# A change to a kernel

A Trainium2 kernel in Tile. Each change is traced through the code before it is run; then its result is given, and at the end why.

## The inputs

From the reference program:

~~~python
kernel_name = 'mk_gnn_resnorm_d1_gnn_r8_5393a1'
~~~

The reference program's inputs, by name, type and shape:

~~~text
x: float32 [6250, 128]
src: int32 [206250]
dst: int32 [206250]
edge_attr_32: float32 [206250, 32]
edge_attr_32_n2: float32 [206250, 32]
edge_weight: float32 [206250]
L0_gnn_rad_W1: float32 [32, 128]
L0_gnn_rad_b1: float32 [128]
L0_gnn_rad_W2: float32 [128, 128]
L0_gnn_rad_b2: float32 [128]
L0_gnn_sph_W1: float32 [32, 128]
L0_gnn_sph_b1: float32 [128]
L0_gnn_sph_W2: float32 [128, 128]
L0_gnn_sph_b2: float32 [128]
L0_gnn_Wq: float32 [128, 128]
L0_gnn_Wk: float32 [128, 128]
L0_gnn_Wv: float32 [128, 128]
~~~

## The kernel

This version passes the check below.

~~~python
import math
from contextlib import ExitStack
import numpy as np
import concourse.bass as bass
import concourse.tile as tile
from concourse import mybir
from concourse.bass import ds
from concourse.masks import make_identity
from concourse._compat import with_exitstack
F32 = mybir.dt.float32
BF16 = mybir.dt.bfloat16
U8 = mybir.dt.uint8
I32 = mybir.dt.int32
AF = mybir.ActivationFunctionType
OP = mybir.AluOpType
AX = mybir.AxisListType
PSUM = bass.MemoryType.PSUM
DRAM = bass.MemoryType.DRAM
SP = mybir.EngineType.SP
WAIT = mybir.DependencyInfo(mybir.DependencyClass.Sync, mybir.DependencyReason.DATA)
P = 128
N = 6250
D = 128
HEADS = 8
HD = D // HEADS
R = 32
E = 206250
GT = 16
QT = 4
NQ = GT // QT
NG = math.ceil(E / (P * GT))
NT = NG * GT
EG = P * GT
EQ = P * QT
QUADS = math.ceil(E / EQ)
NB = math.ceil(N / P)
NBC = 7
ROWS = (NB + 1) * P
W = 32
LB = 4
XQ = 10
RING = 16
CHECK = 20
XL = 3
NEIGHBORS = 16.0
EPS = 1e-5
SCALE = 1.0 / (math.sqrt(HD) * NEIGHBORS)
@with_exitstack
def gnn_kernel(ctx, tc, x, src, dst, weight, edges, rad_W1, rad_b1, rad_W2, rad_b2,
               sph_W1, sph_b1, sph_W2, sph_b2, Wq, Wk, Wv, out):
    nc = tc.nc
    const = ctx.enter_context(tc.tile_pool(name="const", bufs=1))
    dram = ctx.enter_context(tc.tile_pool(name="dram", bufs=1, space=DRAM))
    kv_tab = dram.tile([NB * P, 2 * D], F32, name="kv_tab")
    rel_lin = dram.tile([NT, P], BF16, name="rel_lin")
    acc = dram.tile([ROWS, D], F32, name="acc")
    wkv = const.tile([P, 2 * D], F32, name="wkv")
    wq = const.tile([P, D], F32, name="wq")
    dst_i = const.tile([P, NT], I32, name="dst_i")
    src_i = const.tile([P, NT], I32, name="src_i")
    src_x = const.tile([P, math.ceil(XQ / NQ) * GT], I32, name="src_x")
    scale = const.tile([P, NT], F32, name="scale")
    w1 = const.tile([P, D], F32, name="w1")
    w2 = const.tile([P, 2, D], F32, name="w2")
    b1 = const.tile([P, 2], F32, name="b1")
    b2 = const.tile([P, 2], F32, name="b2")
    bsum = const.tile([P, 1], F32, name="bsum")
    brow = const.tile([3, QT, D], BF16, name="brow")
    onesb = const.tile([3, P], BF16, name="onesb")
    ident = const.tile([P, P], F32, name="ident")
    col = const.tile([P, P], F32, name="col")
    row = const.tile([P, 1], F32, name="row")
    roww = const.tile([P, 1], F32, name="roww")
    ones = const.tile([P, P], F32, name="ones")
    eps = const.tile([P, 1], F32, name="eps")
    rel = const.tile([P, NT], F32, name="rel")
    gb_i = const.tile([1, NG], I32, name="gb_i")
    off = const.tile([P, NG, NQ], F32, name="off")
    rowq = const.tile([P, NG], F32, name="rowq")
    rowp = const.tile([P, NG], F32, name="rowp")
    gb = const.tile([P, NG], F32, name="gb")
    step = const.tile([P, NG - 1], F32, name="step")
    ends = const.tile([P, 8], F32, name="ends")
    general = const.tile([1, 1], I32, name="general")
    gp = ctx.enter_context(tc.tile_pool(name="group", bufs=2))
    ep = ctx.enter_context(tc.tile_pool(name="edge", bufs=2))
    aux = ctx.enter_context(tc.tile_pool(name="aux", bufs=1, space=PSUM))
    side = aux.tile([P, QT * P], F32, name="side")
    colp, rowwp = side[:, :P], side[:, P:P + 1]
    alphas = side[:, 2 * P:2 * P + QT * HEADS].rearrange("p (t h) -> p t h", h=HEADS)
    def quad_of(name, bufs, width=D):
        return ep.tile([P, QT, width], F32, name=name, bufs=bufs)
    def gather(o, table, index):
        return nc.gpsimd.indirect_dma_start(
            out=o, out_offset=None, in_=table,
            in_offset=bass.IndirectOffsetOnAxis(ap=index, axis=0))
    order = [g * NQ + j for g in range(NG) for j in (0, 2, 1, 3) if g * NQ + j < QUADS]
    r_of = {}
    feats_of, relb_of, act_of, kv_of, hot_of, hotT_of, x_of, q_of, msg_of = ({} for _ in range(9))
    po_of, part_of, to_of, tot_of, xT_of, y0_of, kq_of, pick_of, pq_of, pw_of = ({} for _ in range(10))
    def gathers(q, marks=()):
        kv = quad_of("kv", RING, 2 * D)
        for t in range(QT):
            o = gather(kv[:, t, :], kv_tab, src_i[:, q * QT + t:q * QT + t + 1])
            if marks:
                tc.add_manual_dep(o.ins, marks[t].ins.name, WAIT, reason="no gather ahead of TensorE")
        kv_of[q] = kv
    def load_feats(g, mark=None):
        feats_of[g] = gp.tile([P, EG // 2], F32, name="feats")
        o = nc.sync.dma_start(feats_of[g], edges[g])
        if mark is not None:
            tc.add_manual_dep(o.ins, mark.ins.name, WAIT, reason="one signal of TensorE a quad")
    def quads_in(g):
        return min(NQ, QUADS - g * NQ)
    def load_rel(g):
        relb_of[g] = gp.tile([P, EQ], BF16, name="relb")
        r = rel_lin[g * GT:(g + 1) * GT, :].rearrange("(j t) e -> j (t e)", j=NQ)
        nc.sync.dma_start(relb_of[g], r[:, None, :].to_broadcast([NQ, W, EQ]))
    def rows_from(table, at):
        return table.bitcast(U8).rearrange("n b -> (n b)")[ds(at, P * D * 4)].rearrange(
            "(p b) -> p b", p=P)
    def load_x(g, mark=None):
        r_of[g] = nc.values_load(gb_i[:1, g:g + 1], engines=(SP,), min_val=0, max_val=(N - P) * D * 4,
                                 skip_runtime_bounds_check_because="the table is clamped to it")
        x_of[g] = gp.tile([P, D], F32, name="x", bufs=XL + 4)
        o = nc.sync.dma_start(x_of[g].bitcast(U8), rows_from(x, r_of[g]))
        if mark is not None:
            tc.add_manual_dep(o.ins, mark.ins.name, WAIT, reason="one signal of TensorE a quad")
    manual = ctx.enter_context(ExitStack())
    manual.enter_context(tc.manual_schedule())
    nc.sync.dma_start(src_x, src[:, :math.ceil(XQ / NQ) * GT])
    nc.scalar.dma_start(wkv[:, :D], Wk)
    nc.scalar.dma_start(wkv[:, D:], Wv)
    nc.scalar.dma_start(wq, Wq)
    make_identity(nc, ident)
    nc.gpsimd.iota(col, pattern=[[1, P]], base=0, channel_multiplier=0,
                   allow_small_or_imprecise_dtypes=True)
    nc.gpsimd.iota(row, pattern=[[1, 1]], base=0, channel_multiplier=1,
                   allow_small_or_imprecise_dtypes=True)
    nc.vector.memset(ones, 1.0)
    nc.vector.memset(eps, EPS)
    nc.vector.memset(ends, 0.0)
    nc.vector.memset(onesb, 1.0)
    with tc.tile_pool(name="nodes", bufs=1) as nodes, \
            tc.tile_pool(name="nodes_ps", bufs=2, space=PSUM) as nps:
        chunks = [(c, min(QT, NB - c)) for c in range(0, NB, QT)]
        quads_x = order[:XQ]
        xs_of = {}
        smalls = []
        for i, (w, b, bb) in enumerate(((rad_W2, rad_b1, rad_b2), (sph_W2, sph_b1, sph_b2))):
            smalls += [(w2[:, i, :], w), (b1[:, i:i + 1], b[:, None]), (b2[:, i:i + 1], bb[:, None])]
        for i, w in enumerate((rad_W1, sph_W1, rad_W1, sph_W1)):
            smalls.append((w1[i * R:(i + 1) * R, :], w))
        def load_nodes(k):
            c, n = chunks[k]
            xs = ep.tile([P, EQ], F32, name="act", bufs=8).rearrange("p (t d) -> p t d", d=D)
            xs_of[k] = xs
            full = min(n, N // P - c)
            if full > 0:
                nc.sync.dma_start(xs[:, :full, :],
                                  x[c * P:(c + full) * P, :].rearrange("(p n) d -> p n d", p=P))
            if full < n:
                nc.vector.memset(xs[:, full, :], 0.0)
                nc.sync.dma_start(xs[:N - (c + full) * P, full, :], x[(c + full) * P:, :])
        def gather_x(q):
            xs_of[q, "x"] = xs = quad_of("msg", XQ)
            for t in range(QT):
                gather(xs[:, t, :], x, src_x[:, q * QT + t:q * QT + t + 1])
        def turn(k, n):
            pt = nps.tile([P, QT, P], F32, name="pt", bufs=3)
            for i in range(n):
                nc.tensor.transpose(pt[:, i, :], xs_of[k][:, i, :], ident)
            xT_of[k] = nodes.tile([P, QT, P], F32, name="xT", bufs=4)
            nc.scalar.activation(xT_of[k][:, :n, :], pt[:, :n, :], AF.Copy)
        def k_and_v(k, n):
            kvs = quad_of("kv", RING, 2 * D)
            for h in range(0, n, 2):
                m = min(2, n - h)
                pk = nps.tile([P, 2, 2 * D], F32, name="pk", bufs=3)
                for i in range(m):
                    nc.tensor.matmul(pk[:, i, :], xT_of[k][:, h + i, :], wkv, start=True, stop=True)
                nc.vector.tensor_copy(kvs[:, h:h + m, :], pk[:, :m, :])
            return kvs
        def store(k, kvs):
            c, n = chunks[k]
            nc.sync.dma_start(kv_tab[c * P:(c + n) * P, :].rearrange("(p n) d -> p n d", p=P),
                              kvs[:, :n, :])
        qb = nodes.tile([P, NG, NQ], F32, name="qb")
        relT = nodes.tile([P, math.ceil(NT / P), P], BF16, name="relT")
        df = nodes.tile([1, NG * NQ], F32, name="df")
        b_in = nodes.tile([3, 2, D], F32, name="b_in")
        b_left = nodes.tile([3, D], F32, name="b_left")
        b_part = nodes.tile([3, D], BF16, name="b_part")
        b_all = nodes.tile([3, D], F32, name="b_all")
        b_row = nodes.tile([3, 3], F32, name="b_row")
        for i, b in enumerate((rad_b2, sph_b2)):
            smalls.append((b_in[:, i, :], b[None, :].to_broadcast([3, D])))
        def bias_rows():
            nc.vector.tensor_tensor(b_left, b_in[:, 0, :], b_in[:, 1, :], op=OP.add)
            for i in range(3):
                nc.vector.tensor_copy(b_part, b_left)
                nc.vector.tensor_scalar(b_row[:, i:i + 1], row[:3], float(i), None, op0=OP.is_equal)
                if i == 0:
                    nc.vector.tensor_scalar(b_all, b_part, b_row[:, 0:1], None, op0=OP.mult)
                else:
                    nc.vector.scalar_tensor_tensor(b_all, b_part, b_row[:, i:i + 1], b_all,
                                                   op0=OP.mult, op1=OP.add)
                if i < 2:
                    nc.vector.tensor_tensor(b_left, b_left, b_part, op=OP.subtract)
            nc.vector.tensor_copy(brow, b_all[:, None, :].to_broadcast([3, QT, D]))
        def firsts():
            nc.vector.tensor_copy(df, dst_i[:1, ::QT])
        def starts():
            pq = nps.tile([P, NG * NQ], F32, name="pb", bufs=1)
            nc.tensor.matmul(pq, ones[:1, :], df, start=True, stop=True)
            nc.vector.tensor_scalar(qb.rearrange("p g j -> p (g j)"), pq, float(N - W), 0.0,
                                    op0=OP.min, op1=OP.max)
        def receivers(part):
            g = slice(part * NG // 4, (part + 1) * NG // 4)
            t = slice(g.start * GT, g.stop * GT)
            relv = rel[:, t].rearrange("p (g j t) -> p g j t", j=NQ, t=QT)
            nc.vector.tensor_copy(rel[:, t], dst_i[:, t])
            nc.vector.tensor_tensor(
                relv, relv, qb[:, g, :, None].to_broadcast([P, g.stop - g.start, NQ, QT]),
                op=OP.subtract)
        def tables():
            nc.vector.tensor_scalar(gb, qb[:, :, 0], float(N - P), None, op0=OP.min)
            nc.vector.tensor_scalar(gb_i, gb[:1], float(D * 4), None, op0=OP.mult)
            load_x(0)
            for j in range(NQ):
                b = slice(j * W, (j + 1) * W)
                nc.vector.tensor_scalar(roww[b, :], row[b, :], float(j * W), None, op0=OP.subtract)
                nc.vector.tensor_tensor(rowq[b], qb[b, :, j], gb[b], op=OP.subtract)
            nc.vector.tensor_scalar(rowq, rowq, roww, None, op0=OP.add)
            nc.vector.tensor_tensor(off, gb[:, :, None].to_broadcast([P, NG, NQ]), qb, op=OP.subtract)
            nc.vector.tensor_scalar(off, off, row, None, op0=OP.add)
            nc.vector.tensor_copy(rowwp, roww)
            nc.vector.tensor_copy(colp, col)
        def steps():
            nc.vector.tensor_tensor(step, gb[:, 1:], gb[:, :NG - 1], op=OP.subtract)
            nc.vector.tensor_scalar(rowp[:, 1:], step, -1.0, row, op0=OP.mult, op1=OP.add)
            nc.vector.memset(rowp[:, :1], -1.0)
        def turn_rel(t):
            n = min(P, NT - t)
            pt = nps.tile([P, QT, P], F32, name="pt", bufs=3)
            nc.tensor.transpose(pt[:n, 0, :], rel[:, t:t + n], ident)
            nc.scalar.activation(relT[:n, t // P, :], pt[:n, 0, :], AF.Copy)
        def store_rel(a, b):
            for i, n in ((slice(a, min(b, NT // P)), P), (slice(NT // P, b), NT % P)):
                if i.start < i.stop:
                    t = slice(i.start * P, i.start * P + (i.stop - i.start) * n)
                    nc.sync.dma_start(rel_lin[t, :].rearrange("(n p) e -> p n e", p=n), relT[:n, i, :])
        def first_rel():
            turn_rel(0)
            store_rel(0, 1)
            load_rel(0)
        AHEAD = RING - 2
        beside = {3: [firsts], 4: [starts], 5: [lambda: receivers(0)], 6: [tables],
                  7: [first_rel], 10: [lambda: load_feats(0)], 11: [steps]}
        for part in range(1, 4):
            beside.setdefault(7 + part, []).append(lambda part=part: receivers(part))
        for q in quads_x:
            gather_x(q)
        warm = nps.tile([P, NG * NQ], F32, name="pb", bufs=1)
        for _ in range(12):
            nc.tensor.transpose(warm[:, :P], ident, ident)
        for k in range(8):
            load_nodes(k)
            if k == 5:
                nc.sync.dma_start(dst_i, dst)
        work = [(k, n) for k, (c, n) in enumerate(chunks)] + [((q, "x"), QT) for q in quads_x]
        turn(*work[0])
        turn(*work[1])
        for i, (k, n) in enumerate(work):
            if i + 2 < len(work):
                turn(*work[i + 2])
            kvs = k_and_v(k, n)
            for o, w in smalls[i:i + 1]:
                nc.scalar.dma_start(o, w)
            if i >= len(chunks):
                kv_of[k[0]] = kvs
                continue
            store(k, kvs)
            if k + 8 < len(chunks):
                load_nodes(k + 8)
            if k == 4:
                nc.sync.dma_start(src_i, src)
            for f in beside.get(k, []):
                f()
            if i == len(chunks) - 1:
                nc.sync.dma_start(scale, weight)
        for q in order[XQ:AHEAD]:
            gathers(q)
        nc.vector.tensor_tensor(bsum, b2[:, 0:1], b2[:, 1:2], op=OP.add)
        bias_rows()
        for t in range(P, NT, P):
            turn_rel(t)
        store_rel(1, math.ceil(NT / P))
        nc.vector.tensor_scalar(scale, scale, SCALE, None, op0=OP.mult)
    with tc.tile_pool(name="ps", bufs=1, space=PSUM) as pp:
        def pick(g):
            n = quads_in(g)
            pick_of[g] = gp.tile([P, NQ, W], F32, name="pick")
            nc.vector.tensor_tensor(
                pick_of[g][:, :n, :], colp[:, None, :W].to_broadcast([P, n, W]),
                off[:, g, :n, None].to_broadcast([P, n, W]), op=OP.is_equal)
        def turn_q(g):
            n = quads_in(g)
            pt = pp.tile([P, EQ], F32, name="pq", bufs=2)
            o = nc.tensor.matmul(pt[:, :n * W], x_of[g], pick_of[g][:, :n, :], start=True, stop=True)
            for m in made:
                tc.declare_no_dep(o.ins, m.ins, reason="VectorE has read it")
            xT_of[g] = gp.tile([P, P], F32, name="xT")
            return lambda: nc.scalar.activation(xT_of[g][:, :n * W], pt[:, :n * W], AF.Copy)
        def make_q(g):
            n = quads_in(g) * W
            pt = pp.tile([P, EQ], F32, name="pq", bufs=2)
            nc.tensor.matmul(pt[:n, :D], xT_of[g][:, :n], wq, start=True, stop=True)
            q_of[g] = gp.tile([P, D], F32, name="q")
            return lambda: nc.scalar.activation(q_of[g][:n, :], pt[:n, :D], AF.Copy)
        def one_hots_T(g):
            hotT_of[g] = gp.tile([P, EQ], F32, name="hotT")
            nc.vector.tensor_tensor(hotT_of[g], relb_of[g], rowwp.to_broadcast([P, EQ]),
                                    op=OP.is_equal)
        def one_hots(g):
            hot_of[g] = gp.tile([P, GT, W], F32, name="hot", bufs=3)
            nc.vector.tensor_tensor(
                hot_of[g], rel[:, g * GT:(g + 1) * GT, None].to_broadcast([P, GT, W]),
                colp[:, None, :W].to_broadcast([P, GT, W]), op=OP.is_equal)
        def hidden_of(q, i):
            g, j = divmod(q, NQ)
            r0, c0 = 2 * R * (j // 2) + i * R, EQ * (j % 2)
            act_of[q, i] = pp.tile([P, EQ], F32, name="ph", bufs=2)
            return nc.tensor.matmul(act_of[q, i], w1[r0:r0 + R, :],
                                    feats_of[g][r0:r0 + R, c0:c0 + EQ], start=True, stop=True)
        made = []
        def q_at_edges(q):
            g, j = divmod(q, NQ)
            b = slice(j * W, (j + 1) * W)
            pq_of[q] = pp.tile([P, EQ], F32, name="pq", bufs=2).rearrange("p (t d) -> p t d", d=D)
            made.clear()
            for t in range(QT):
                o = nc.tensor.matmul(pq_of[q][:, t, :], hotT_of[g][b, t * P:(t + 1) * P],
                                     q_of[g][b, :], start=True, stop=True)
                made.append(o)
            return o
        def after(o, mark):
            tc.add_manual_dep(o.ins, mark.ins.name, WAIT, reason="one signal of TensorE a quad")
        def first_layers(q):
            return [hidden_of(q, i) for i in range(2)][-1]
        def silus(q, mark):
            for i in range(2):
                act = ep.tile([P, EQ], F32, name="act", bufs=8)
                o = nc.scalar.activation(act, act_of[q, i], AF.Silu, bias=b1[:, i:i + 1])
                if i == 0:
                    after(o, mark)
                act_of[q, i] = act
        def weigh(q):
            pw = pp.tile([P, EQ], F32, name="pw", bufs=2)
            nc.tensor.matmul(pw, onesb, brow.rearrange("p t d -> p (t d)"), start=True, stop=False)
            pw = pw_of[q] = pw.rearrange("p (t d) -> p t d", d=D)
            for t in range(QT):
                for i in range(2):
                    o = nc.tensor.matmul(pw[:, t, :], act_of[q, i][:, t * P:(t + 1) * P], w2[:, i, :],
                                         start=False, stop=(t == QT - 1 and i == 1))
            return o
        def multiply(q, mark=None):
            kq_of[q] = quad_of("kq", 3)
            o = nc.vector.tensor_tensor(kq_of[q], pq_of[q], kv_of[q][:, :, :D], op=OP.mult)
            if mark is not None:
                after(o, mark)
        def scores(q, t=slice(0, QT)):
            n = t.stop - t.start
            m = kq_of[q][:, t, :]
            nc.vector.tensor_tensor(m, pw_of[q][:, t, :], m, op=OP.mult)
            alpha = alphas[:, t, :]
            nc.vector.tensor_reduce(alpha, m.rearrange("p t (h e) -> p t h e", e=HD), AX.X, OP.add)
            nc.vector.tensor_tensor(
                alpha, alpha,
                scale[:, q * QT + t.start:q * QT + t.stop, None].to_broadcast([P, n, HEADS]),
                op=OP.mult)
            return alpha
        def messages(q, alpha, t=slice(0, QT)):
            if t.start == 0:
                msg_of[q] = quad_of("msg", XQ)
            nc.vector.tensor_tensor(
                msg_of[q][:, t, :].rearrange("p t (h e) -> p t h e", e=HD),
                kv_of[q][:, t, D:].rearrange("p t (h e) -> p t h e", e=HD),
                alpha[:, :, :, None].to_broadcast([P, t.stop - t.start, HEADS, HD]), op=OP.mult)
        def sum_quads(g, t, j=None):
            if g not in po_of:
                po_of[g] = pp.tile([P, D], F32, name="po")
            for j in range(NQ) if j is None else (j,):
                o = nc.tensor.matmul(po_of[g][j * W:(j + 1) * W, :], hot_of[g][:, j * QT + t, :],
                                     msg_of[g * NQ + j][:, t, :], start=(t == 0), stop=(t == QT - 1))
            return o
        def wide_one_hots(q):
            t = slice(q * QT, (q + 1) * QT)
            d = gp.tile([P, QT], F32, name="d", bufs=NQ)
            nc.vector.tensor_copy(d, dst_i[:, t])
            nc.vector.tensor_scalar(d, d, gb[:, q // NQ:q // NQ + 1], None, op0=OP.subtract)
            hot_of[q, "wide"] = ep.tile([P, EQ], F32, name="act", bufs=8).rearrange(
                "p (t r) -> p t r", r=P)
            nc.vector.tensor_tensor(hot_of[q, "wide"], d[:, :, None].to_broadcast([P, QT, P]),
                                    colp[:, None, :].to_broadcast([P, QT, P]), op=OP.is_equal)
        def sum_wide(q, t, start=False, stop=False):
            nc.tensor.matmul(po_of[q // NQ], hot_of[q, "wide"][:, t, :], msg_of[q][:, t, :],
                             start=start, stop=stop)
        def place(g):
            to = to_of[g] = gp.tile([P, 2, P], F32, name="to")
            if g < NG - 1:
                nc.vector.tensor_scalar(to[:, 0, :], colp, rowq[:, g:g + 1], None, op0=OP.is_equal)
            nc.vector.tensor_scalar(to[:, 1, :], colp, rowp[:, g:g + 1], None, op0=OP.is_equal)
        def part_sums(g):
            n = quads_in(g) * W
            part_of[g] = gp.tile([P, D], F32, name="part")
            nc.scalar.activation(part_of[g][:n, :], po_of[g][:n, :], AF.Copy)
        def sum_group(g):
            n, part, to = quads_in(g) * W, part_of[g], to_of[g]
            ph = pp.tile([P, EQ], F32, name="pq", bufs=2)
            nc.tensor.matmul(ph[:, :D], to[:n, 0, :], part[:n, :], start=True, stop=(g == 0))
            if g:
                nc.tensor.matmul(ph[:, :D], to[:, 1, :], tot_of[g - 1], start=False, stop=True)
            tot_of[g] = gp.tile([P, D], F32, name="tot")
            return lambda: nc.scalar.activation(tot_of[g], ph[:, :D], AF.Copy)
        def statistics(g):
            first = g // LB * LB if g < NG - 3 else g
            if g == first:
                y0_of[g] = (gp.tile([P, LB, D], F32, name="y0"), gp.tile([P, LB, 2], F32, name="mv"))
            y0, mv = y0_of[first]
            k = g - first + 1
            nc.vector.tensor_tensor(y0[:, k - 1, :], tot_of[g], x_of[g], op=OP.add)
            st = gp.tile([P, 6], F32, name="st")
            nc.vector.bn_stats(st, y0[:, k - 1, :])
            nc.vector.bn_aggr(mv[:, k - 1, :], st)
            if k == LB or g >= NG - 4:
                sd = gp.tile([P, LB], F32, name="sd")
                nc.scalar.activation(sd[:, :k], mv[:, :k, 1], AF.Sqrt, bias=eps)
                rs = gp.tile([P, LB], F32, name="rs")
                nc.vector.reciprocal(rs[:, :k], sd[:, :k])
                shift = gp.tile([P, LB], F32, name="shift")
                nc.vector.scalar_tensor_tensor(shift[:, :k], mv[:, :k, 0], -1.0, rs[:, :k],
                                               op0=OP.mult, op1=OP.mult)
                for i in range(k):
                    nc.scalar.activation(y0[:, i, :], y0[:, i, :], AF.Identity,
                                         scale=rs[:, i:i + 1], bias=shift[:, i:i + 1])
                    written.append((first + i, y0[:, i, :]))
        def write_rows(n=1):
            for _ in range(min(n, len(written))):
                g, y = written.pop(0)
                nc.sync.dma_start(rows_from(out, r_of.pop(g)), y.bitcast(U8))
        def outside(o, values, low, high):
            lo = gp.tile([values.shape[0], 2], F32, name="lo", bufs=2)
            nc.vector.tensor_reduce(lo[:, 0:1], values, AX.X, OP.min)
            nc.vector.tensor_reduce(lo[:, 1:2], values, AX.X, OP.max)
            nc.vector.tensor_scalar(lo[:, 0:1], lo[:, 0:1], float(low), None, op0=OP.is_lt)
            nc.vector.scalar_tensor_tensor(o, lo[:, 1:2], float(high), lo[:, 0:1],
                                           op0=OP.is_gt, op1=OP.add)
        checks = [lambda: outside(ends[:, 0:1], rel, 0, W - 1),
                  lambda: outside(ends[:, 1:2], rowq, 0, P - 1),
                  lambda: outside(ends[:, 2:3], step, 0, P),
                  lambda: outside(ends[:, 3:4], gb[:, :1], 0, 0),
                  lambda: outside(ends[:, 4:5], gb[:, NG - 1:], N - P, N - P)]
        def verdict():
            pe = pp.tile([P, D], F32, name="po")
            nc.tensor.matmul(pe[:1, :8], ones[:, :1], ends, start=True, stop=True)
            found = gp.tile([1, 1], F32, name="found")
            nc.vector.tensor_reduce(found, pe[:1, :8], AX.X, OP.add)
            nc.vector.tensor_scalar(general, found, 0.0, None, op0=OP.is_gt)
        written = []
        pick(0)
        turn_q(0)()
        make_q(0)()
        one_hots_T(0)
        one_hots(0)
        load_feats(1)
        load_rel(1)
        for g in range(1, XL):
            load_x(g)
        silus(order[0], first_layers(order[0]))
        pick(1)
        q_at_edges(order[0])
        silus(order[1], first_layers(order[1]))
        multiply(order[0])
        mark = None
        for g in range(NG):
            last = g == NG - 1
            for slot, j in enumerate((0, 2, 1, 3)):
                q = g * NQ + j
                i = g * NQ + slot
                if q >= QUADS:
                    continue
                turned, past = None, mark
                if slot == 0 and g == CHECK + len(checks) + 1:
                    verdict()
                mark = weigh(q)
                if slot == 0 and g + 1 < NG:
                    turned = turn_q(g + 1)
                if slot == 1 and 2 <= g:
                    turned = sum_group(g - 2)
                if slot == 2 and g + 1 < NG:
                    turned = make_q(g + 1)
                if 1 <= g:
                    for t in ((), (0, 1), (2, 3))[slot] if last else ((), (0, 1), (2,), (3,))[slot]:
                        mark = sum_quads(g - 1, t)
                if last and slot == 2:
                    po_of[g] = pp.tile([P, EQ], F32, name="ph", bufs=2)[:, :D]
                    for t in range(QT):
                        sum_wide(order[i - 2], t, start=(t == 0))
                if i + 2 < len(order):
                    first_layers(order[i + 2])
                if i + 1 < len(order):
                    mark = q_at_edges(order[i + 1])
                if i + 2 < len(order):
                    silus(order[i + 2], mark)
                if turned:
                    turned()
                if 1 <= g and slot == 3:
                    part_sums(g - 1)
                if i + AHEAD < len(order):
                    gathers(order[i + AHEAD], [mark] * QT)
                if i + 1 < len(order):
                    multiply(order[i + 1], mark)
                    messages(q, scores(q))
                if slot == 0:
                    if g + XL < NG:
                        load_x(g + XL, past)
                if slot == 2 and g + 2 < NG:
                    load_feats(g + 2, past)
                    load_rel(g + 2)
                if slot == 1:
                    if g + 1 < NG:
                        one_hots_T(g + 1)
                    if g + 2 < NG:
                        pick(g + 2)
                    if 1 <= g < NG - 1:
                        place(g - 1)
                    if last:
                        wide_one_hots(g * NQ + 1)
                        place(g)
                        n = nc.values_load(general, min_val=0, max_val=1)
                if last and slot == 0:
                    wide_one_hots(g * NQ + 2)
                    place(g - 1)
                write_rows()
                if slot == (2 if last else 3) and 2 <= g:
                    statistics(g - 2)
                if slot == 3:
                    if g + 1 < NG - 1:
                        one_hots(g + 1)
                    if g + 1 == NG - 1:
                        wide_one_hots((g + 1) * NQ)
                    if CHECK <= g < CHECK + len(checks):
                        checks[g - CHECK]()
        g, q = NG - 1, order[-1]
        part_sums(g - 1)
        sum_group(g - 1)()
        for t in range(QT):
            sum_wide(order[-2], t)
        nc.tensor.matmul(po_of[g], to_of[g][:, 1, :], tot_of[g - 1], start=False, stop=False)
        ys, mv, sd, rs, shift = (gp.tile([P, LB, D], F32, name="y0"), gp.tile([P, LB, 2], F32, name="mv"),
                                 *(gp.tile([P, LB], F32, name=o) for o in ("sd", "rs", "shift")))
        def moments(k, total):
            nc.vector.tensor_tensor(ys[:, k, :], total, x_of[g - 1 + k], op=OP.add)
            st = gp.tile([P, 6], F32, name="st")
            nc.vector.bn_stats(st, ys[:, k, :])
            nc.vector.bn_aggr(mv[:, k, :], st)
            nc.scalar.activation(sd[:, k:k + 1], mv[:, k, 1:2], AF.Sqrt, bias=eps)
        halves = (slice(0, QT // 2), slice(QT // 2, QT))
        messages(q, scores(q, halves[0]), halves[0])
        for t in range(QT // 2):
            sum_wide(q, t)
        moments(0, tot_of[g - 1])
        alpha = scores(q, halves[1])
        nc.vector.reciprocal(rs[:, 0:1], sd[:, 0:1])
        nc.vector.scalar_tensor_tensor(shift[:, 0:1], mv[:, 0, 0:1], -1.0, rs[:, 0:1],
                                       op0=OP.mult, op1=OP.mult)
        messages(q, alpha, halves[1])
        for t in range(QT // 2, QT):
            sum_wide(q, t, stop=(t == QT - 1))
        nc.scalar.activation(ys[:, 0, :], ys[:, 0, :], AF.Identity, scale=rs[:, 0:1],
                             bias=shift[:, 0:1])
        written.append((g - 1, ys[:, 0, :]))
        write_rows(LB)
        moments(1, po_of[g])
        nc.vector.reciprocal(rs[:, 1:2], sd[:, 1:2])
        y = ys[:, 1, :]
        nc.vector.tensor_scalar(y, y, mv[:, 1, 0:1], rs[:, 1:2], op0=OP.subtract, op1=OP.mult)
        nc.sync.dma_start(out[N - P:, :], y)
    manual.close()
    def scatter_add(index, values):
        nc.gpsimd.indirect_dma_start(out=acc, out_offset=bass.IndirectOffsetOnAxis(ap=index, axis=0),
                                     in_=values, in_offset=None, compute_op=OP.add)
    def general_group(g):
        with tc.tile_pool(name="lg", bufs=1) as lg, tc.tile_pool(name="lb", bufs=1) as lb, \
                tc.tile_pool(name="lps", bufs=1, space=PSUM) as pp:
            feats = lg.tile([P, EG // 2], F32, name="feats_l")
            nc.sync.dma_start(feats, edges[ds(g, 1)].rearrange("o p e -> (o p) e"))
            cols = ds(g * GT, GT)
            src_g = lg.tile([P, GT], I32, name="src_g")
            nc.vector.tensor_copy(src_g, src_i[:, cols])
            dst_g = lg.tile([P, GT], I32, name="dst_g")
            nc.vector.tensor_copy(dst_g, dst_i[:, cols])
            dstf_g = lg.tile([P, GT], F32, name="dstf_g")
            nc.vector.tensor_copy(dstf_g, dst_g)
            scale_g = lg.tile([P, GT], F32, name="scale_g")
            nc.vector.tensor_copy(scale_g, scale[:, cols])
            for j in range(NQ):
                kv = lb.tile([P, QT, 2 * D], F32, name="kv_l")
                qe = lb.tile([P, QT, D], F32, name="qe_l")
                xe = lb.tile([P, QT, D], F32, name="xe_l")
                for t in range(j * QT, (j + 1) * QT):
                    gather(kv[:, t % QT, :], kv_tab, src_g[:, t:t + 1])
                    gather(xe[:, t % QT, :], x, dst_g[:, t:t + 1])
                px = pp.tile([P, QT, P], F32, name="px_l")
                for t in range(QT):
                    nc.tensor.transpose(px[:, t, :], xe[:, t, :], ident)
                nc.vector.tensor_copy(xe, px)
                pq = pp.tile([P, QT, D], F32, name="pq_l")
                for t in range(QT):
                    nc.tensor.matmul(pq[:, t, :], xe[:, t, :], wq, start=True, stop=True)
                nc.vector.tensor_copy(qe, pq)
                r0, c0 = 2 * R * (j // 2), EQ * (j % 2)
                act = lb.tile([P, 2, EQ], F32, name="act_l")
                for i in range(2):
                    ph = pp.tile([P, EQ], F32, name="ph_l")
                    r = slice(r0 + i * R, r0 + (i + 1) * R)
                    nc.tensor.matmul(ph, w1[r, :], feats[r, c0:c0 + EQ], start=True, stop=True)
                    nc.scalar.activation(act[:, i, :], ph, AF.Silu, bias=b1[:, i:i + 1])
                pt = pp.tile([P, EQ], F32, name="pt_l")
                for i in range(2):
                    nc.tensor.matmul(pt, w2[:, i, :], act[:, i, :], start=(i == 0), stop=(i == 1))
                wt = act[:, 0, :]
                nc.vector.tensor_scalar(wt, pt, bsum, None, op0=OP.add)
                pw = pp.tile([P, QT, D], F32, name="pw_l")
                for t in range(QT):
                    nc.tensor.transpose(pw[:, t, :], wt[:, t * P:(t + 1) * P], ident)
                m = qe
                nc.vector.tensor_tensor(m, qe, kv[:, :, :D], op=OP.mult)
                nc.vector.tensor_tensor(m, m, pw, op=OP.mult)
                alpha = lb.tile([P, QT, HEADS], F32, name="alpha_l")
                nc.vector.tensor_reduce(alpha, m.rearrange("p t (h e) -> p t h e", e=HD), AX.X, OP.add)
                nc.vector.tensor_tensor(
                    alpha, alpha,
                    scale_g[:, j * QT:(j + 1) * QT, None].to_broadcast([P, QT, HEADS]), op=OP.mult)
                msg = xe
                nc.vector.tensor_tensor(
                    msg.rearrange("p t (h e) -> p t h e", e=HD),
                    kv[:, :, D:].rearrange("p t (h e) -> p t h e", e=HD),
                    alpha[:, :, :, None].to_broadcast([P, QT, HEADS, HD]), op=OP.mult)
                for t in range(QT):
                    d = dstf_g[:, j * QT + t:j * QT + t + 1]
                    pd = pp.tile([P, P], F32, name="pd")
                    nc.tensor.transpose(pd, d.to_broadcast([P, P]), ident)
                    same = lb.tile([P, P], F32, name="same")
                    nc.vector.tensor_scalar(same, pd, d, None, op0=OP.is_equal)
                    earlier = lb.tile([P, P], F32, name="earlier")
                    nc.vector.tensor_tensor(earlier, same, before, op=OP.mult)
                    to = lb.tile([P, 4], F32, name="to")
                    nc.vector.tensor_reduce(to[:, 0:1], earlier, AX.X, OP.max)
                    nc.vector.tensor_tensor(to[:, 1:2], spare, d, op=OP.subtract)
                    nc.vector.tensor_tensor(to[:, 2:3], to[:, 1:2], to[:, 0:1], op=OP.mult)
                    to_i = lb.tile([P, 1], I32, name="to_i")
                    nc.vector.tensor_tensor(to_i, to[:, 2:3], d, op=OP.add)
                    ps = pp.tile([P, D], F32, name="ps_l")
                    nc.tensor.matmul(ps, same, msg[:, t, :], start=True, stop=True)
                    part = lb.tile([P, D], F32, name="part_l")
                    nc.scalar.activation(part, ps, AF.Copy)
                    scatter_add(to_i, part)
    def general_rows(r):
        with tc.tile_pool(name="ln", bufs=1) as lp:
            a = lp.tile([P, D], F32, name="a")
            nc.sync.dma_start(a, acc[ds(r, P), :])
            st = lp.tile([P, 6], F32, name="st_l")
            nc.vector.bn_stats(st, a)
            mv = lp.tile([P, 2], F32, name="mv_l")
            nc.vector.bn_aggr(mv, st)
            sd = lp.tile([P, 1], F32, name="sd_l")
            nc.scalar.activation(sd, mv[:, 1:2], AF.Sqrt, bias=eps)
            rs = lp.tile([P, 1], F32, name="rs_l")
            nc.vector.reciprocal(rs, sd)
            y = lp.tile([P, D], F32, name="y_l")
            nc.vector.tensor_scalar(y, a, mv[:, 0:1], rs, op0=OP.subtract, op1=OP.mult)
            nc.sync.dma_start(out[ds(r, P), :], y)
    with tc.If(n == 0, preferred_fallthrough_block=False) as held:
        pass
    with held.Else():
        before = const.tile([P, P], F32, name="before")
        nc.vector.tensor_scalar(before, col, row, None, op0=OP.is_lt)
        spare = const.tile([P, 1], F32, name="spare")
        nc.vector.tensor_scalar(spare, row, float(NB * P), None, op0=OP.add)
        nc.sync.dma_start(acc[:N, :], x)
        with tc.For_i(0, NG, 1) as g:
            general_group(g)
        with tc.For_i(0, N - P, P) as r:
            general_rows(r)
        general_rows(N - P)
_WEIGHTS = ["rad_W1", "rad_b1", "rad_W2", "rad_b2", "sph_W1", "sph_b1", "sph_W2", "sph_b2",
            "Wq", "Wk", "Wv"]
def _columns(v, mode):
    return np.pad(np.asarray(v), (0, NT * P - E), mode=mode).reshape(NT, P).T
def _features(*both):
    halves = [np.pad(np.asarray(v), ((0, NT * P - E), (0, 0))).reshape(NG, 2, EG // 2, R)
              for v in both]
    return np.stack(halves, axis=2).transpose(0, 1, 2, 4, 3).reshape(NG, P, EG // 2)
def kernel(**inputs):
    import concourse.bacc as bacc
    from concourse.bass_utils import run_bass_kernel_spmd
    given = {
        "x": inputs["x"],
        "src": _columns(inputs["src"], "edge"),
        "dst": _columns(inputs["dst"], "edge"),
        "weight": _columns(inputs["edge_weight"], "constant"),
        "edges": _features(inputs["edge_attr_32"], inputs["edge_attr_32_n2"]),
        **{w: inputs["L0_gnn_" + w] for w in _WEIGHTS},
    }
    nc = bacc.Bacc("TRN2", target_bir_lowering=False, num_devices=1)
    arrays, args = {}, []
    for name, v in given.items():
        v = np.ascontiguousarray(v)
        arrays[f"in_{name}"] = v
        args.append(nc.dram_tensor(f"in_{name}", v.shape, mybir.dt.from_np(v.dtype),
                                   kind="ExternalInput").ap())
    out = nc.dram_tensor("out_0", (N, D), F32, kind="ExternalOutput").ap()
    with tile.TileContext(nc) as tc:
        gnn_kernel(tc, *args, out)
    return run_bass_kernel_spmd(nc, [arrays], core_ids=[0]).results[0]["out_0"]
~~~

## The check

Each version is built for the chip and then run in the instruction-level simulator with its race detector on. The run must end, and the outputs must be finite and agree with the reference within bounds. A version can fail by a data race, a semaphore race, a deadlock, NaN or inf, wrong values, a read of memory that it has not written, or a refusal by the build. The simulator fills memory that was never written with NaN and refuses most reads of bytes that still belong to an earlier tile. Tile gives a tile its slot at its first write; tiles of one tag take their slots in the order in which the code first writes them, while other ready work may be reordered; a deadlock over slots is found when the kernel is built.

## Change 1, to the kernel above

~~~diff
--- before.py
+++ after.py
@@ -39,6 +39,8 @@
 W = 32
 LB = 4
 XQ = 10
+X_FREE = 13
+X_CHUNK = 3
 RING = 16
 CHECK = 20
 XL = 3
@@ -162,16 +164,20 @@
             if full < n:
                 nc.vector.memset(xs[:, full, :], 0.0)
                 nc.sync.dma_start(xs[:N - (c + full) * P, full, :], x[(c + full) * P:, :])
-        def gather_x(q):
-            xs_of[q, "x"] = xs = quad_of("msg", XQ)
-            for t in range(QT):
-                gather(xs[:, t, :], x, src_x[:, q * QT + t:q * QT + t + 1])
+        def gather_x(q, t, mark=None):
+            if t == 0:
+                xs_of[q, "x"] = quad_of("msg", XQ)
+            o = gather(xs_of[q, "x"][:, t, :], x, src_x[:, q * QT + t:q * QT + t + 1])
+            if mark is not None:
+                tc.add_manual_dep(o.ins, mark.ins.name, WAIT, reason="a signal behind the chunk's own")
         def turn(k, n):
             pt = nps.tile([P, QT, P], F32, name="pt", bufs=3)
             for i in range(n):
                 nc.tensor.transpose(pt[:, i, :], xs_of[k][:, i, :], ident)
             xT_of[k] = nodes.tile([P, QT, P], F32, name="xT", bufs=4)
-            nc.scalar.activation(xT_of[k][:, :n, :], pt[:, :n, :], AF.Copy)
+            for h in range(0, n, 2):
+                m = slice(h, min(h + 2, n))
+                nc.scalar.activation(xT_of[k][:, m, :], pt[:, m, :], AF.Copy)
         def k_and_v(k, n):
             kvs = quad_of("kv", RING, 2 * D)
             for h in range(0, n, 2):
@@ -259,8 +265,12 @@
                   7: [first_rel], 10: [lambda: load_feats(0)], 11: [steps]}
         for part in range(1, 4):
             beside.setdefault(7 + part, []).append(lambda part=part: receivers(part))
-        for q in quads_x:
-            gather_x(q)
+        x_tiles = [(q, t) for q in quads_x for t in range(QT)]
+        behind = []
+        def gathers_x(n):
+            for _ in range(min(n, len(x_tiles))):
+                gather_x(*x_tiles.pop(0), behind.pop(0) if behind else None)
+        gathers_x(X_FREE)
         warm = nps.tile([P, NG * NQ], F32, name="pb", bufs=1)
         for _ in range(12):
             nc.tensor.transpose(warm[:, :P], ident, ident)
@@ -280,6 +290,9 @@
             if i >= len(chunks):
                 kv_of[k[0]] = kvs
                 continue
+            for _ in range(X_CHUNK):
+                behind.append(nc.tensor.transpose(warm[:, :P], ident, ident))
+            gathers_x(X_CHUNK if k + 1 < len(chunks) else len(x_tiles))
             store(k, kvs)
             if k + 8 < len(chunks):
                 load_nodes(k + 8)
~~~

### Trace

**Step 1. The hunks in order.**
- Hunk 1 adds `X_FREE = 13` and `X_CHUNK = 3`.
- Hunk 2a: `gather_x(q, t, mark=None)` emits one gather per call. It makes the "msg" tile (XQ = 10 slots) at t == 0 and adds an optional manual edge from a TensorE instruction.
- Hunk 2b: `turn` splits its one ScalarE copy, "pt" (3 banks) to "xT" (4 slots), into pieces of two chunk slices.
- Hunk 3: the ten up-front `gather_x(q)` calls become the list `x_tiles`, the list `behind` and `gathers_x(X_FREE)`.
- Hunk 4: each chunk iteration emits three transposes into `warm[:, :P]` (tag "pb", bufs=1, PSUM), then further gathers.

**Step 2. Counts.** NB = ceil(6250/128) = 49, and `range(0, 49, 4)` gives 13 chunks, k = 0..12, the last with n = 1. `order[:10]` is 0,2,1,3,4,6,5,7,8,10, so `x_tiles` holds 40 entries. Thirteen go first with `behind` empty, which leaves 27. Each chunk appends three marks and pops three: k = 0 leaves 24, k = 4 leaves 12, k = 8 leaves 0. For k = 9..12 `min(n, len(x_tiles))` is 0, so no gather is emitted, but the transposes are still appended. `behind` never runs short for k = 0..8. All 40 gathers are emitted.

**Step 3. Is a "msg" tile used before it is made?** The list is quad-major with t = 0 first, so `xs_of[q, "x"]` exists before t = 1..3. The split at 13 leaves order[3] with t = 0 made and t = 1..3 coming at k = 0, and the same tile is found in the dictionary. The first reader is `turn(*work[13])`, traced at i = 11. The last gather is traced at k = 8, so every slice has a writer before that read. The highest index column is 10*4+3 = 43, inside `src_x` width 3*16 = 48. Ten tiles fill ten slots. Nothing is wrong here.

**Step 4. Can the manual edges form a cycle by themselves?** A gather popped at k waits for a transpose of the same k, which was traced before it. TensorE reaches that transpose after `turn(*work[i + 2])` and `k_and_v`. For k = 0..8 these touch work items up to 10, all node chunks loaded by SP, with no need of an x gather. The edges therefore run forward only.

**Step 5. The split copy in `turn`.** For n = 4 the slices are 0:2 and 2:4, for n = 1 the slice is 0:1. Together they cover exactly `:n`. `k_and_v` reads `xT_of[k][:, h + i, :]` for the same slices. Both reads of "pt" are ScalarE reads of PSUM with fp32 output to SBUF, which is legal. The slot of "pt" is released after both. This closes.

**Step 6. Who else uses the "pb" slot?** The line before the loop is `warm = nps.tile([P, NG * NQ], F32, name="pb", bufs=1)`, 404 fp32 columns, 1616 bytes, one bank. The other user is in `starts()`: `pq = nps.tile([P, NG * NQ], F32, name="pb", bufs=1)`, followed by `nc.tensor.matmul(pq, ones[:1, :], df, start=True, stop=True)`. It runs from `beside = {3: [firsts], 4: [starts], ...}`, so at k = 4. In the pool "pt" takes 3 banks, "pk" 3 and "pb" 1; with `side` that makes 8, so there is one slot for both tiles.

Before the change the last accessor of `warm` was the twelfth warm-up transpose, ahead of everything in the loop. The slot was free long before k = 4.

**Step 7. The same tag by hand after the change.** TensorE trace order around the slot is:
- twelve transposes into `warm`, whose first write takes the slot;
- k = 0, 1, 2, 3: three transposes into `warm` each;
- k = 4: three into `warm`, then, from `for f in beside.get(k, [])`, the matmul into `pq`, the second tile of the tag;
- k = 5..12: three more each into `warm`, 24 in all.

The matmul into `pq` is the first write of that tile, so it needs the slot. The slot is given back only when every accessor of `warm` has run, and the last of those is the third transpose of k = 12. That transpose stands behind the `pq` matmul.

**Step 8. Could the later transposes be moved ahead of the matmul?** They read only `ident` and write only `warm`, so data alone would permit it. But the whole part is inside `manual.enter_context(tc.manual_schedule())`, opened before the nodes pool and closed by `manual.close()` at the end. The code relies on the written order in this region: the placement of `turned`, `past` and `mark` makes sense only when the engine order is as written. On one TensorE queue in written order, the matmul waits for the release of `warm`, and the release waits for transposes queued behind the matmul. The definition of `manual_schedule` is not printed. If ready work were reordered inside it, the 24 transposes could run first and the cycle would dissolve; that is the remaining doubt.

**Step 9. Could the slot instead be handed over early, giving a race or stale data?** Release depends on all accessors of a tile, so an early handover would need `warm` to be cut into two tiles at k = 4. Nothing does that; the Python object `warm` stays the same tile for all 13 chunks. `qb`, which reads `pq` through VectorE, would be at risk only under such a handover. The cycle comes before any data question.

**Step 10. What hangs on `pq`.** `qb` feeds `receivers`, `tables`, `first_rel` and `load_x(0)`, so the matmul is not dead work that could be dropped. The remaining places, the legality of transposing `ident` fp32 into fp32 PSUM and the final `len(x_tiles)` at k = 12 (zero), are sound.

**Step 11. Weighing.** Gather counts, tile order, indices and the split copy all hold. The one fault is the single "pb" slot: `warm` is now live through k = 12 while `pq` claims its slot at k = 4 on the same in-order engine. The forecast is a deadlock over the slot, found when the kernel is built, with a small chance of passing should the scheduler hoist the later transposes.

Verdict before the run: it deadlocks (chance of passing: 6 in 100).

### Result

The version deadlocked.

~~~text
DeadlockException: Deadlock detected!
Tile pb_391 (needed by I-392, InstMatmult from kernel.py::221) is waiting for a slot of tag 'pb' (without tag= or offset=, a tile's tag is its name) of pool 'nodes_ps' (bufs=1); all of that tag's slots are held by pb_174.
If the tiles on a line above must be live at the same time, raise bufs= for their tag or give some of them another tag.
  line 738, in kernel: with tile.TileContext(nc) as tc:
~~~

## Trying a fix

Step 7 found it: pb_174 is `warm`, held through k = 12, and pb_391 is `pq`, whose matmul I-392 in `starts()` needs the same single slot at k = 4. The banks are all taken, so a repair must let both uses share one tile.

~~~diff
--- before.py
+++ after.py
@@ -218,5 +218,5 @@
             nc.vector.tensor_copy(df, dst_i[:1, ::QT])
         def starts():
-            pq = nps.tile([P, NG * NQ], F32, name="pb", bufs=1)
+            pq = warm
             nc.tensor.matmul(pq, ones[:1, :], df, start=True, stop=True)
             nc.vector.tensor_scalar(qb.rearrange("p g j -> p (g j)"), pq, float(N - W), 0.0,
~~~

`warm` already has the 404 columns of `pq` and is assigned before `starts()` runs, so no second `pb` slot is requested. The matmul overwrites every column with `start=True`. The transposes of k = 5 must wait for the VectorE read into `qb`, which depends only on earlier work, so no cycle returns. No bank is added. The remaining risk is a fault in the marked gathers that the build error hid; it looks small. Chance of passing: 88 in 100.

The patched version passed the check.

The pass confirms that one shared tile ends the slot deadlock and that the marked gathers, on which the forecast left a doubt, hold in the check; it was not run on a chip. The patch cures the fault and keeps the whole change. It adds an order: the transposes of k = 5 wait for the VectorE read into `qb`. "must let both uses share one tile" is too strong: a new tile of the tag for each chunk's transposes would also end the cycle by the release rule, untried.

## Why change 1 failed

The rule that decides the case comes from the description of Tile: a tag has `bufs` slots, and the release of a tile depends on all its accessors. With `bufs=1`, the next tile's first write waits for the last of them. Before the change, `warm` had no accessor after the twelve warm-up transposes, so its slot was free before `starts()` asked for it.

On a chip. The build stops while the instructions are being ordered, so no program exists and nothing reaches a chip.

The trace in hindsight. Step 7 decided it and holds: 24 transposes into `warm` come after the `pq` matmul. Step 8 left a doubt, since the definition of `manual_schedule` is not printed; the failing build settles it for this version, because the later transposes were not hoisted out of the cycle. It also answers step 9: the slot was not handed over early. The pass of the patched version fits steps 2 to 5, which found the gather counts, tiles, forward edges and split copy sound.

To carry over. When a change adds a late access to an old tile, list every tile of its tag and pool: with bufs=1, a tile of that tag first written between the old last access and the new one must now wait for the new access. Where the new access is itself ordered behind that first write, as on one in-order queue or through data, the build deadlocks; otherwise the tile only waits. With more bufs the build deadlocks once tiles that each have an access ordered behind that first write hold all of the tag's slots.
